# A change to a kernel

A Trainium2 kernel in raw Bass. Each change is traced through the code before it is run; then its result is given, and at the end why.

## The inputs

From the reference program:

~~~python
kernel_name = 'mk_decoder_postln_d1_seqx_r2_e2dfc6'
~~~

The reference program's inputs, by name, type and shape:

~~~text
x: float32 [2, 2048, 512]
ctx_1024: float32 [2, 77, 512]
mask_Bx1x1xS2_ff0: float32 [2, 1, 1, 77]
L0_attn_Wqkv: float32 [1536, 512]
L0_attn_Wout: float32 [512, 512]
L0_attn_bout: float32 [512]
L0_xattn_Wq: float32 [512, 512]
L0_xattn_bq: float32 [512]
L0_xattn_Wk: float32 [512, 512]
L0_xattn_bk: float32 [512]
L0_xattn_Wv: float32 [512, 512]
L0_xattn_bv: float32 [512]
L0_xattn_Wo: float32 [512, 512]
L0_xattn_bo: float32 [512]
L0_ffn_w1: float32 [8, 512, 256]
L0_ffn_b1: float32 [8, 256]
L0_ffn_w2: float32 [8, 256, 512]
L0_ffn_b2: float32 [8, 512]
L0_ffn_centroids: float32 [8, 512]
L0_ffn_w_route: float32 [8, 512]
~~~

## The kernel

This version passes the check below. Parts that the changes do not touch are left out, as marked.

~~~python
from contextlib import ExitStack
import concourse.bass as bass
from concourse import mybir
F32, F16, BF16 = mybir.dt.float32, mybir.dt.float16, mybir.dt.bfloat16
ALU, ACT, AX = mybir.AluOpType, mybir.ActivationFunctionType, mybir.AxisListType
B, T, D, H, DH = 2, 2048, 512, 16, 32
S2 = 77
E, DE = 8, 256
N = B * T
P = 128
KT = D // P
HG = P // DH
NG = H // HG
CH = 512
NC = N // CH
CPB = T // CH
TT = CH // P
FT = E * DE // P
EPS = 1e-5
NEG = -1e9
XS = 32.0
WS = 512.0
UN = 1.0 / (XS * WS)
QK = XS * XS
MASKED = -1e30
TERMS = ((0, 0), (1, 0), (0, 1))
class Count:
    def __init__(self, nc, stack, name, per):
        self.sem, self.per = stack.enter_context(nc.semaphore(name)), per
    def lead(self, engine, made=0):
        engine.sem_inc(self.sem, self.per - made)
    def at(self, lap, k):
        return (lap + 1) * self.per + k + 1
def sems(nc, stack, name, n):
    return [stack.enter_context(nc.semaphore(f"{name}{s}")) for s in range(n)]
# ... lines 36 to 41 left out
def project(nc, S, xT, wqkvT, ctxT, wk, wv, woutT, wq, wo, w1, w2, centroids, routeT, smalls, bk, bv, b2,
# ... lines 43 to 45 left out
    NB, NQ, NV, NU = 8, 4, 2, 2
    RAWS = 2
    KVC = B * S2
    half = lambda t: t.rearrange("p t n -> p (t n)")
# ... lines 50 to 55 left out
    NP = len(pieces)
# ... lines 57 to 60 left out
    ITEMS = []
# ... lines 62 to 69 left out
        who = "act" if ITEMS[n][0] == "key" else "dve"
        return who, sum(("act" if kind == "key" else "dve") == who for kind, _, _ in ITEMS[:n + 1])
    with ExitStack() as stack:
        sb = lambda *a: stack.enter_context(nc.sbuf_tensor(*a))
        sem = lambda name: stack.enter_context(nc.semaphore(name))
# ... lines 75 to 89 left out
        b2_raw, b2_lo = sb("b2_raw", [3 * DH, D], F32), sb("b2_lo", [3 * DH, D], F16)
# ... lines 91 to 102 left out
        prod_ready, hi_ready, dve_took, act_took = (sem(n) for n in (
            "prod_ready", "hi_ready", "dve_took", "act_took"))
        piece_hi, piece_lo = sem("piece_hi"), sem("piece_lo")
        b2_loaded, b2_ready = sem("b2_loaded"), sem("b2_ready")
        consts, squared, norm_ready, cent_ready, route_ready = (sem(n) for n in (
            "consts", "squared", "norm_ready", "cent_ready", "route_ready"))
# ... lines 109 to 240 left out
        def _(dve):
# ... lines 242 to 259 left out
            for u in range(NC):
# ... lines 261 to 269 left out
                for j in range(TT):
# ... lines 271 to 273 left out
                        dve.wait_ge(v_stored[k % NV], 16 * (k // NV))
                    nc.vector.tensor_scalar(v_out[:, k % NV], prod[:, n % NB], UN, None, ALU.mult).then_inc(dve_took, 1)
                if u == 1:
                    dve.wait_ge(squared, 1)
# ... lines 278 to 286 stand in the diff
                    dve.wait_ge(consts, 4)
                    nc.vector.tensor_copy(S["ident16"][:], S["ident"][:]).then_inc(b2_ready, 1)
                if u == 2:
                    dve.wait_ge(norm_ready, 1)
                    nc.vector.tensor_scalar(cent[:], cent[:], cent_rn[:], None, ALU.mult).then_inc(cent_ready, 1)
# ... lines 292 to 305 left out
                    nc.vector.tensor_scalar(S["route_p"][0][:], route_raw[:], WS, None,
                                            ALU.mult).then_inc(route_ready, 1)
                    dve.wait_ge(route_ready, 1)
                    nc.vector.scalar_tensor_tensor(S["route_p"][1][:], route_raw[:], WS, S["route_p"][0][:], ALU.mult,
                                                   ALU.subtract).then_inc(route_ready, 1)
        @block.tensor
        def _(pe):
            def product(n):
                if n >= NB:
                    who, count = taken(n - NB)
                    pe.wait_ge(act_took if who == "act" else dve_took, count)
                return prod[:, n % NB]
# ... lines 318 to 355 left out
def self_attention(nc, S, x_rows, q_parts, k_parts, v_rows, o_parts, inv_rows):
# ... lines 357 to 372 left out
    ADDS = [n for tiles in POOLED for n in tiles[1:]]
    NP = 5
# ... lines 375 to 389 left out
    SCALE = DH ** -0.5 / QK
# ... lines 391 to 412 left out
        lead = 0.0
# ... lines 414 to 457 left out
    with ExitStack() as stack:
        sb = lambda *a: stack.enter_context(nc.sbuf_tensor(*a))
# ... lines 460 to 467 left out
        ident = sb("ident_bf", [P, P], BF16)
# ... lines 469 to 485 left out
        made, const_ready, factors_ready = (stack.enter_context(nc.semaphore(s)) for s in
# ... lines 487 to 498 left out
        added = Count(nc, stack, "added", 2 * len(ADDS))
# ... lines 500 to 504 left out
        scaled = Count(nc, stack, "scaled", 2 * CPB)
# ... lines 506 to 803 left out
                aux(0, n)
            pe.wait_ge(factors_ready, 2)
            laps(pe, step)
def load_rows(sp, S, x_rows, o_parts, n):
# ... lines 808 to 819 stand in the diff
    AT_O = AT_PV + (HG + 1) * NG
    AT_TURN = [AT_PV + max(g * (HG + 1) - 1, 0) for g in range(NG)]
# ... lines 822 to 844 stand in the diff
    def turned(g):
        return W["work"][0:S2, g % 2].rearrange("p (h n) -> p h n", h=HG)
    def nth(uses, k):
        return uses[:k].count(uses[k])
    with ExitStack() as stack:
        sb = lambda *a: stack.enter_context(nc.sbuf_tensor(*a))
# ... lines 851 to 853 left out
        stats3, agg3, rstd3 = sb("stats3", [P, TT, 6], F32), sb("agg3", [P, TT, 2], F32), sb("rstd3", [P, TT], F32)
        smax, ssum = sb("smax", [P, TT, H], F32), sb("ssum", [P, TT, H], F32)
        square, rnorm = sb("square", [P, TT], F32), sb("rnorm", [P, TT], F32)
        logit, weight = sb("logit", [P, TT, E], F32), sb("weight", [P, TT, E], F32)
# ... lines 858 to 865 stand in the diff
            return Count(nc, stack, name, 2 * per)
        def sem(name):
            return stack.enter_context(nc.semaphore(name))
        x_loaded, oT_loaded, kv_loaded = S["x_loaded"], S["oT_loaded"], sem("kv_loaded")
        stored = sems(nc, stack, "stored", 2)
        w_loaded, cleared = sem("expert_w_loaded"), sem("cleared")
        c_ready = count("c_ready", NUSE)
        act_read = count("act_read", USES.count("act"))
        dve_read = count("dve_read", USES.count("dve"))
        hi_ready = count("hi_ready", TT + NG + TT)
        biased = count("biased", 2)
        summed, spread, varied = count("summed", 2 * TT), count("spread", 2 * TT), count("varied", 2)
# ... lines 878 to 892 stand in the diff
        def at(c, i, u, k):
# ... lines 894 to 899 stand in the diff
            def slot(i, u, with_chain=True, with_experts=True):
                for n, stage in enumerate(STAGES):
                    if with_chain:
                        chain(i, u, stage)
                    if with_experts and experts:
                        for f in range(FROM[n], FROM[n] + FILL[n]):
                            experts(i, u, f, *UNITS[f])
                if with_experts and finish:
                    finish(i, u)
            return slot
        def run(engine, slot, weights_used=False):
            slot(-1, 1, with_experts=False)
            if weights_used:
                engine.wait_ge(w_loaded, 16 * len(weights))
            with engine.Fori(0, LOOPED) as i:
                slot(i, 0)
                slot(i, 1)
            slot(LOOPED, 0)
            slot(LOOPED, 1, with_chain=False)
        def lead(engine, chain_counts, expert_counts):
            for c in chain_counts:
                c.lead(engine, made=c.per // 2)
            for c in expert_counts:
                c.lead(engine)
        @block.sync
        def _(sp):
# ... lines 926 to 932 left out
            def load_next(i, u):
                sp.wait_ge(dve_read.sem, at(dve_read, i, u, nth(USES, AT_O + TT - 1)))
                load_rows(sp, S, x_rows, o_parts, chunk(i, u) + 1)
                load_context(chunk(i, u) + 1)
            def store(i, u):
# ... lines 938 to 960 stand in the diff
            def root(var, c, width):
                nc.gpsimd.tensor_tensor(var, var, power[:, 0:width], ALU.pow).then_inc(c.sem, 1)
            def chain(i, u, stage):
                if stage == "out":
                    pool.wait_ge(x_loaded, 16 * (chunk(i, u) + 1))
                    add_row(W["bout_bc"], biased)
                    pool.wait_ge(varied.sem, at(varied, i, u, 0))
# ... lines 968 to 971 left out
                elif stage.startswith("scores"):
                    at_end = int(stage[-1])
                    for j in ([at_end - 1] if at_end else []) + ([at_end] if at_end == TT - 1 else []):
                        pool.wait_ge(inverted.sem, at(inverted, i, u, j))
                        nc.gpsimd.tensor_tensor(soft[:, j], soft[:, j], ssum[:, j, :].rearrange(
                            "p (h a) -> p h a", a=1).broadcast_to([P, H, S2]), ALU.mult).then_inc(probs_ready.sem, 1)
                elif stage == "out2":
                    pool.wait_ge(varied.sem, at(varied, i, u, 1))
                    root(rstd[:], rooted, TT)
                elif stage == "route":
                    pool.wait_ge(square_held.sem, at(square_held, i, u, 0))
                    nc.gpsimd.tensor_tensor(rnorm[:], square[:], power[:, 0:TT], ALU.pow).then_inc(norm_rooted.sem, 1)
# ... lines 984 to 1000 stand in the diff
                                             ACT.Copy, scale=XS).then_inc(hi_ready.sem, 1)
                elif stage == "query":
                    for o in range(KT):
                        bank = wait_product(i, u, AT_Q + o)
                        nc.scalar.activation(xq[:, o], bank, ACT.Identity, bias=W["bq_sb"][:, o:o + 1],
# ... lines 1006 to 1016 stand in the diff
                        bank = wait_product(i, u, AT_TURN[g] + h)
                        nc.scalar.activation(turned(g)[:, h], bank[0:S2], ACT.Copy).then_inc(act_read.sem, 1)
                elif stage.startswith("pv"):
                    g = int(stage[-1])
                    bank = wait_product(i, u, AT_VAL[g])
                    nc.scalar.activation(oT[:, 0, g], bank, ACT.Copy, scale=XS).then_inc(hi_ready.sem, 1)
                elif stage == "route":
                    for j in range(TT):
                        act.wait_ge(normed.sem, at(normed, i, u, TT + j))
                        nc.scalar.activation(soft[:].rearrange("p j h s -> p (j h s)")[:, j * D:(j + 1) * D],
                                             x2[p][:, j], ACT.Square,
                                             accum_out=square[:, j:j + 1]).then_inc(squared.sem, 1)
# ... lines 1029 to 1053 stand in the diff
                return cps[:, (u * NUSE + k) % CB]
            def lo_part(i, u, k, hi_index, dst, hi):
                bank = cps[:, (u * NUSE + k) % CB]
                if len(dst.shape) == 3:
                    bank = bank.rearrange("p (t n) -> p t n", t=KT)
                dve.wait_ge(hi_ready.sem, at(hi_ready, i, u, hi_index))
                nc.vector.scalar_tensor_tensor(dst, bank, XS, hi, ALU.mult, ALU.subtract).then_inc(dve_read.sem, 1)
            def spreads(rows, st, ag, rs, c, i, u, which, source, k0):
                c_sum, c_spread, c_var, _, _ = c
                for j in range(TT):
                    if j > 0:
                        dve.wait_ge(c_sum.sem, at(c_sum, i, u, which * TT + j - 1))
                    dve.wait_ge(source.sem, at(source, i, u, k0 + j))
                    nc.vector.bn_stats(st[:, j], rows[:, j]).then_inc(c_sum.sem, 1)
                    if j > 0:
                        nc.vector.bn_aggr(ag[:, j - 1], st[:, j - 1]).then_inc(c_spread.sem, 1)
                dve.wait_ge(c_sum.sem, at(c_sum, i, u, which * TT + TT - 1))
                dve.wait_ge(c_spread.sem, at(c_spread, i, u, which * TT + TT - 2))
                nc.vector.tensor_scalar(rs[:, 0:TT - 1], ag[:, 0:TT - 1, 1], EPS, None, ALU.add)
                nc.vector.bn_aggr(ag[:, TT - 1], st[:, TT - 1]).then_inc(c_spread.sem, 1)
                dve.wait_ge(c_spread.sem, at(c_spread, i, u, which * TT + TT - 1))
                nc.vector.tensor_scalar(rs[:, TT - 1:TT], ag[:, TT - 1:TT, 1], EPS, None,
                                        ALU.add).then_inc(c_var.sem, 1)
# ... lines 1077 to 1083 left out
            def softmax_start(i, u, j):
                for h in range(HG):
                    bank = wait_product(i, u, AT_S + j * HG + h)
                    nc.vector.scalar_tensor_tensor(
                        soft[:, j].rearrange("p (g h) s -> p g h s", h=HG)[:, :, h],
                        bank[:, 0:NG * S2].rearrange("p (g s) -> p g s", g=NG), SCALE,
                        mask_sb[:].rearrange("p (a s) -> p a s", a=1).broadcast_to([P, NG, S2]), ALU.mult,
                        ALU.add).then_inc(dve_read.sem, 1)
# ... lines 1092 to 1100 stand in the diff
                if stage == "out":
                    dve.wait_ge(biased.sem, at(biased, i, u, 0))
                    for j in range(TT):
                        bank = wait_product(i, u, AT_OUT + j)
                        nc.vector.scalar_tensor_tensor(x1[:, j], bank, UN, x1[:, j], ALU.mult,
                                                       ALU.add).then_inc(dve_read.sem, 1)
# ... lines 1107 to 1109 left out
                elif stage == "turn1":
                    for j in range(TT):
                        cols = slice(j * P, (j + 1) * P)
# ... lines 1113 to 1127 left out
                elif stage == "out2":
                    dve.wait_ge(biased.sem, at(biased, i, u, 1))
                    dve.wait_ge(stored[p], stored_at(i + u))
                    for j in range(TT):
                        bank = wait_product(i, u, AT_O + j)
                        nc.vector.scalar_tensor_tensor(x2[p][:, j], bank, UN, x1[:, j], ALU.mult,
                                                       ALU.add).then_inc(dve_read.sem, 1)
                    spreads(x2[p], stats, agg, rstd, chain_norm, i, u, 1, dve_read, nth(USES, AT_O))
                elif stage == "norm2":
                    norm(x2[p], agg, rstd, chain_norm, i, u, 1)
# ... lines 1138 to 1163 stand in the diff
                                                ALU.is_ge).then_inc(routed.sem, 1)
                    dve.wait_ge(routed.sem, at(routed, i, u, 7))
                    nc.vector.tensor_tensor(logit[:], logit[:], top[:, :, 0:1].broadcast_to([P, TT, E]),
                                            ALU.subtract).then_inc(routed.sem, 1)
                elif stage == "gate":
                    dve.wait_ge(gate_exped.sem, at(gate_exped, i, u, 0))
                    nc.vector.tensor_tensor(weight[:], weight[:], chosen[:], ALU.mult).then_inc(routed.sem, 1)
                    dve.wait_ge(routed.sem, at(routed, i, u, 9))
                    nc.vector.reduce_sum(gsum[:], weight[:], AX.X).then_inc(routed.sem, 1)
                    dve.wait_ge(routed.sem, at(routed, i, u, 10))
                    nc.vector.reciprocal(gsum[:], gsum[:]).then_inc(routed.sem, 1)
                    dve.wait_ge(routed.sem, at(routed, i, u, 11))
# ... lines 1176 to 1211 stand in the diff
        def _(pe):
            lead(pe, (c_ready,), (f_ready,))
            def chain_bank(i, u, k):
                if k >= CB:
                    who = USES[k - CB]
                    c, n = (act_read if who == "act" else dve_read), nth(USES, k - CB)
                else:
                    who = USES[NUSE + k - CB]
                    c = act_read if who == "act" else dve_read
                    n = nth(USES, NUSE + k - CB) - c.per // 2
# ... lines 1222 to 1232 stand in the diff
                    last = nc.tensor.matmul(bank, lhs(a, t), rhs(b, t), start=(n == 0), stop=(n == len(steps) - 1))
                return last
            def chain(i, u, stage):
                p = parity(u)
                if stage in ("out", "out2"):
                    if stage == "out":
                        pe.wait_ge(oT_loaded, 16 * (chunk(i, u) + 1))
                        k0, w = AT_OUT, W["wout_p"]
                    else:
                        pe.wait_ge(dve_read.sem, at(dve_read, i, u, nth(USES, AT_O - 1)))
                        k0, w = AT_O, W["wo_p"]
# ... lines 1244 to 1247 left out
                elif stage in ("turn1", "turn2"):
                    k0, src, done = (AT_T1, x1, 0) if stage == "turn1" else (AT_T2, x2[p], TT)
# ... lines 1250 to 1262 left out
                elif stage.startswith("scores"):
# ... lines 1264 to 1268 left out
                    for g in range(NG):
                        for h, bank in enumerate(banks):
                            rows = slice(h * DH, (h + 1) * DH)
                            last = nc.tensor.matmul(bank[:, g * S2:(g + 1) * S2], xq[rows, g, j * P:(j + 1) * P],
# ... lines 1273 to 1275 left out
                elif stage.startswith("probs"):
                    g = int(stage[-1])
                    pe.wait_ge(probs_ready.sem, at(probs_ready, i, u, TT - 1))
                    for h in range(HG):
                        bank = chain_bank(i, u, AT_TURN[g] + h)
                        for j in range(TT):
                            last = nc.tensor.transpose(bank[0:S2, j * P:(j + 1) * P], soft[:, j, g * HG + h], ident[:])
                        last.then_inc(c_ready.sem, 1)
                elif stage.startswith("pv"):
                    g = int(stage[-1])
                    bank = chain_bank(i, u, AT_VAL[g])
                    pe.wait_ge(act_read.sem, at(act_read, i, u, nth(USES, AT_TURN[g] + HG - 1)))
                    for h in range(HG):
                        f = (g * HG + h) * DH
                        last = nc.tensor.matmul(bank[h * DH:(h + 1) * DH], vals[:, f:f + DH], turned(g)[:, h],
                                                start=True, stop=True)
# ... lines 1292 to 1325 stand in the diff
    dram = lambda name, shape, dt: nc.dram_tensor(name, shape, dt).ap()
    q_parts, k_parts, o_parts = (dram(n, [2, D, N], F16) for n in ("q_parts", "k_parts", "o_parts"))
    v_rows = dram("v_rows", [N, D], F32)
# ... lines 1329 to 1334 stand in the diff
                  (S["bq_sb"][:], bq), (S["b1_sb"][:], b1)]
# ... lines 1336 to 1342 stand in the diff
                            ("power", [P, H], F32), ("bout_bc", [P, D], F32), ("bo_bc", [P, D], F32),
                            ("bq_sb", [P, KT], F32), ("b1_sb", [P, FT], F32), ("b2_parts", [3 * DH, D], F16), ("ident16", [P, P], F16)):
        S[name] = stack.enter_context(nc.sbuf_tensor("keep_" + name, shape, dt))
    for name, shape in (("wout_p", [P, KT, D]), ("wq_p", [P, KT, D]), ("wo_p", [P, KT, D]),
                        ("route_p", [P, KT, 2 * E])):
        S[name] = [stack.enter_context(nc.sbuf_tensor(f"{name}_{s}", shape, F16)) for s in ("hi", "lo")]
# ... lines 1349 to 1355 stand in the diff
            W[name] = stack.enter_context(nc.sbuf_tensor(name, shape, dt))
# ... lines 1357 to 1372 stand in the diff
def kernel(**inputs):
    import numpy as np
    import concourse.bacc as bacc
    from concourse.bass_utils import run_bass_kernel_spmd
    a = {k: np.asarray(inputs[k]) for k in _INPUTS}
    arrays = {
        "x_rows": a["x"].reshape(N, D), "xT": a["x"].reshape(N, D).T, "ctxT": a["ctx_1024"].reshape(B * S2, D).T,
        "mask": a["mask_Bx1x1xS2_ff0"], "wqkvT": a["L0_attn_Wqkv"].T, "woutT": a["L0_attn_Wout"].T,
        "bout": a["L0_attn_bout"], "wq": a["L0_xattn_Wq"], "bq": a["L0_xattn_bq"].reshape(KT, P).T,
        "wk": a["L0_xattn_Wk"], "bk": a["L0_xattn_bk"].reshape(KT, P).T, "wv": a["L0_xattn_Wv"],
        "bv": a["L0_xattn_bv"], "wo": a["L0_xattn_Wo"],
        "bo": a["L0_xattn_bo"], "w1": a["L0_ffn_w1"], "b1": a["L0_ffn_b1"].reshape(FT, P).T, "w2": a["L0_ffn_w2"],
# ... lines 1385 to 1391 stand in the diff
    r = run_bass_kernel_spmd(nc, [{f"{k}_in": v for k, v in arrays.items()}], core_ids=[0])
    return r.results[0]["out"].reshape(B, T, D)
~~~

## The check

Each version is built for the chip and then run in the instruction-level simulator with its race detector on. The run must end, and the outputs must be finite and agree with the reference within bounds. A version can fail by a data race, a semaphore race, a deadlock, NaN or inf, wrong values, a read of memory that it has not written, or a refusal by the build. The simulator fills memory that was never written with NaN and refuses most reads of bytes that still belong to an earlier tile.

## Change 1, to the kernel above

~~~diff
--- before.py
+++ after.py
@@ -278,9 +278,9 @@
                     nc.vector.tensor_scalar(cent_ss[:], cent_ss[:], 1e-24, None, ALU.max).then_inc(squared, 1)
                 if u == 3:
                     dve.wait_ge(b2_loaded, 48)
-                    nc.vector.tensor_scalar(S["b2_parts"][:], b2_raw[:], XS, None, ALU.mult).then_inc(b2_ready, 1)
+                    nc.vector.tensor_scalar(S["b2_parts"][:], b2_raw[:], WS, None, ALU.mult).then_inc(b2_ready, 1)
                     dve.wait_ge(b2_ready, 1)
-                    nc.vector.scalar_tensor_tensor(b2_lo[:], b2_raw[:], XS, S["b2_parts"][:], ALU.mult,
+                    nc.vector.scalar_tensor_tensor(b2_lo[:], b2_raw[:], WS, S["b2_parts"][:], ALU.mult,
                                                    ALU.subtract).then_inc(b2_ready, 1)
                     dve.wait_ge(b2_ready, 2)
                     nc.vector.tensor_copy(S["b2_parts"][DH:2 * DH], b2_lo[DH:2 * DH]).then_inc(b2_ready, 1)
@@ -808,12 +808,12 @@
     rows = bass.ds(n * CH, CH)
     sp.dma_start(S["x1"][:], x_rows[rows, :].rearrange("(j p) d -> p j d", p=P)).then_inc(S["x_loaded"], 16)
     sp.dma_start(S["oT"][:], o_parts[:, :, rows].rearrange("s (t p) n -> p s t n", p=P)).then_inc(S["oT_loaded"], 16)
-def chains(nc, W, S, weights, x_rows, o_parts, mask, k_ctx, v_ctx, out):
+def chains(nc, W, S, weights, x_rows, o_parts, mask, k_ctx, v_ctx, gate_rows, out):
     SCALE = DH ** -0.5
     GS = XS
     USES = (["dve"] * TT + ["dve"] * TT + ["act"] * KT + ["dve"] * (TT * HG)
             + ["act"] * HG + (["act"] * HG + ["dve"]) * (NG - 1) + ["dve"] + ["dve"] * TT + ["dve"] * TT
-            + ["dve"] + ["act"])
+            + ["dve"] * 2)
     AT_OUT, AT_T1, AT_Q = 0, TT, 2 * TT
     AT_S = AT_Q + KT
     AT_PV = AT_S + TT * HG
@@ -822,23 +822,29 @@
     AT_VAL = [AT_TURN[g + 1] + HG for g in range(NG - 1)] + [AT_O - 1]
     AT_T2 = AT_O + TT
     AT_R = AT_T2 + TT
-    AT_G = AT_R + 1
     NUSE, CB, FB = len(USES), 4, 4
-    UNITS = []
-    for e in range(E + 1):
-        UNITS += [("hidden", e, n) for n in range(2) if e < E]
-        UNITS += [("bias", 0, j) for j in range(TT) if e == 1] + [("expert", e - 1, j) for j in range(TT) if e > 0]
+    UNITS = [("hidden", 0, n) for n in range(2)] + [("turn", 0, r) for r in range(2)]
+    UNITS += [("hidden", 0, n) for n in range(2, FT)]
+    UNITS += [("out", q, j) for j in range(TT) for q in range(KT)]
     NUNIT = len(UNITS)
-    F_USES = ["act" if kind == "hidden" else "dve" for kind, _, _ in UNITS]
-    assert 2 * NUSE % CB == 0 and 2 * NUNIT % FB == 0
-    PLAN = [("out", 1), ("norm1", 2), ("turn1", 4), ("query", 1), ("scores0", 3), ("scores1", 6), ("scores2", 6),
-            ("scores3", 6), ("probs0", 0), ("probs1", 1), ("pv0", 1), ("probs2", 0), ("pv1", 1), ("probs3", 0),
-            ("pv2", 3), ("pv3", 1), ("out2", 6), ("norm2", 3), ("turn2", 2), ("route", 5), ("gate", 0)]
+    F_AT, F_USES = [], []
+    for kind, q, _ in UNITS:
+        F_USES += [] if kind == "out" and q else ["dve" if kind == "out" else "act"]
+        F_AT.append(len(F_USES) - 1)
+    NF = len(F_USES)
+    H_AT = [F_AT[UNITS.index(("hidden", 0, n))] for n in range(FT)]
+    T_AT = [F_AT[UNITS.index(("turn", 0, r))] for r in range(2)]
+    assert NUSE % 2 == 0 and 2 * NUSE % CB == 0 and 2 * NF % FB == 0
+    PLAN = [("out", 1), ("norm1", 4), ("turn1", 1), ("query", 0), ("scores0", 2), ("scores1", 4), ("scores2", 4),
+            ("scores3", 4), ("probs0", 0), ("probs1", 1), ("pv0", 1), ("probs2", 0), ("pv1", 1), ("probs3", 0),
+            ("pv2", 1), ("pv3", 1), ("out2", 4), ("norm2", 2), ("turn2", 1), ("route", 2), ("gate", 0)]
     STAGES, FILL = zip(*PLAN)
     assert sum(FILL) == NUNIT
     FROM = [sum(FILL[:n]) for n in range(len(FILL))]
     LOOPED = (NC - 2) // 2
-    x1, x2, x2T, oT, soft, hT, hidden = (W[k] for k in ("x1", "x2", "x2T", "oT", "soft", "hT", "hidden"))
+    assert FROM[STAGES.index("turn2")] > UNITS.index(("hidden", 0, FT - 1))
+    x1, x2, x2T, oT, soft, hT, hidden, gate_bc = (
+        W[k] for k in ("x1", "x2", "x2T", "oT", "soft", "hT", "hidden", "gate_bc"))
     x1T = W["work"][:, 0].bitcast(F16).rearrange("p (s t n) -> p s t n", s=2, t=KT)
     xq = W["work"][:, 1].rearrange("p (t n) -> p t n", t=KT)
     ident, power = W["ident"], W["power"]
@@ -858,8 +864,7 @@
         top, chosen, gsum = sb("top", [P, TT, 8], F32), sb("chosen", [P, TT, E], F32), sb("gsum", [P, TT], F32)
         gates = sb("gates", [P, TT, E], F32)
         gate_parts = sb("gate_parts", [P, TT, 3, DH], F16)
-        gates_un = [sb(f"gates_un{a}", [P, TT, E], F32) for a in range(2)]
-        gT = [sb(f"gT{a}", [3 * DH, TT, P], F16) for a in range(2)]
+        gT, gT_rows = sb("gT", [3 * DH, TT, P], F16), sb("gT_rows", [E, CH], F32)
         cps = stack.enter_context(nc.psum_tensor("cps", [P, CB, CH], F32))
         fps = stack.enter_context(nc.psum_tensor("fps", [P, FB, CH], F32))
         def count(name, per):
@@ -878,15 +883,16 @@
         rooted = count("rooted", 2)
         normed = count("normed", 2 * TT)
         masked = count("masked", 1)
-        smaxed, negated, exped = count("smaxed", TT), count("negated", TT), count("exped", TT)
-        inverted, probs_ready = count("inverted", TT), count("probs_ready", TT)
+        smaxed, shifted, exped = count("smaxed", TT), count("shifted", TT), count("exped", TT)
+        ssummed, inverted, probs_ready = count("ssummed", TT), count("inverted", TT), count("probs_ready", TT)
         squared, square_held, norm_rooted = count("squared", TT), count("square_held", 1), count("norm_rooted", 1)
         routed = count("routed", 15)
-        gate_exped, gated = count("gate_exped", 1), count("gated", 1)
-        f_ready = count("f_ready", NUNIT)
-        gelu_done = count("gelu_done", 2 * E)
-        h_hi, h_lo = count("h_hi", 2 * E), count("h_lo", 2 * E)
-        added = count("acc_added", TT * (E + 1))
+        gate_exped = count("gate_exped", 1)
+        f_ready = count("f_ready", NF)
+        f_act_read, added = count("f_act_read", F_USES.count("act")), count("acc_added", TT)
+        gates_stored, gates_spread = sem("gates_stored"), sems(nc, stack, "gates_spread", 2)
+        scaled = count("scaled", FT)
+        h_hi, h_lo = count("h_hi", FT), count("h_lo", FT)
         summed3, spread3, varied3 = count("summed3", TT), count("spread3", TT), count("varied3", 1)
         rooted3, normed3 = count("rooted3", 1), count("normed3", TT)
         block = stack.enter_context(nc.Block())
@@ -894,6 +900,10 @@
             return c.at(i, u * (c.per // 2) + k)
         def chunk(i, u):
             return 2 * i + u + 1
+        def late_tile(kind, q, n):
+            if kind == "hidden":
+                return n - 2
+            return FT - 2 + q if kind == "out" and n == 0 and q < 2 else -1
         def parity(u):
             return 1 - u
         def program(chain, experts=None, finish=None):
@@ -938,23 +948,32 @@
                 sp.wait_ge(normed3.sem, at(normed3, i, u, TT - 1))
                 sp.dma_start(out[bass.ds((chunk(i, u) - 1) * CH, CH), :].rearrange("(j p) d -> p j d", p=P),
                              x2[u][:]).then_inc(stored[u], 16)
+            def spread_gates(i, u):
+                sp.wait_ge(f_act_read.sem, at(f_act_read, i, u, nth(F_USES, T_AT[1])))
+                sp.dma_start(gate_rows[u], gT_rows[:]).then_inc(gates_stored, 16)
+                sp.wait_ge(gates_stored, 16 * (2 * i + u + 1))
+                for e in range(E):
+                    sp.wait_ge(scaled.sem, at(scaled, i, u, 2 * (e - 2) + 1))
+                    sp.dma_start(gate_bc[:, e % 2], gate_rows[u, e].partition_broadcast(P)).then_inc(
+                        gates_spread[e % 2], 16)
             start_stored(sp, stored)
             load_context(0)
             for dst, src in weights:
                 sp.dma_start(dst, src).then_inc(w_loaded, 16)
             load_next(-1, 1)
-            with sp.Fori(0, LOOPED) as i:
-                for u in range(2):
-                    load_next(i, u)
-                    store(i, u)
-            store(LOOPED, 0)
+            for n in range(NC):
+                spread_gates(n // 2, n % 2)
+                if n > 0:
+                    store((n - 1) // 2, (n - 1) % 2)
+                if n < NC - 2:
+                    load_next(n // 2, n % 2)
             store(LOOPED, 1)
             for s in stored:
                 sp.wait_ge(s, stored_at(NC // 2))
         @block.gpsimd
         def _(pool):
             nc.gpsimd.memset(gate_parts[:], 0.0).then_inc(cleared, 1)
-            lead(pool, (biased, rooted, probs_ready, norm_rooted), (rooted3,))
+            lead(pool, (biased, rooted, probs_ready, norm_rooted), (rooted3, scaled))
             def add_row(row, c):
                 nc.gpsimd.tensor_tensor(x1[:], x1[:], row[:].rearrange("p (a n) -> p a n", a=1).broadcast_to(
                     [P, TT, D]), ALU.add).then_inc(c.sem, 1)
@@ -984,17 +1003,24 @@
             def finish(i, u):
                 pool.wait_ge(varied3.sem, at(varied3, i, u, 0))
                 root(rstd3[:], rooted3, TT)
-            run(pool, program(chain, finish=finish))
+            def experts(i, u, f, kind, q, n):
+                if kind == "hidden":
+                    e = n // 2
+                    pool.wait_ge(gates_spread[e % 2], 16 * (E // 2 * (2 * i + u) + e // 2 + 1))
+                    pool.wait_ge(f_act_read.sem, at(f_act_read, i, u, nth(F_USES, H_AT[n])))
+                    nc.gpsimd.tensor_tensor(hidden[:, n % 4], hidden[:, n % 4], gate_bc[:, e % 2],
+                                            ALU.mult).then_inc(scaled.sem, 1)
+            run(pool, program(chain, experts, finish))
         @block.scalar
         def _(act):
-            lead(act, (act_read, hi_ready, exped, squared, gate_exped), (gelu_done, h_hi))
+            lead(act, (act_read, hi_ready, exped, squared, gate_exped), (f_act_read, h_hi))
             def wait_product(i, u, k):
                 act.wait_ge(c_ready.sem, at(c_ready, i, u, k))
                 return cps[:, (u * NUSE + k) % CB]
             def chain(i, u, stage):
                 p = parity(u)
                 if stage in ("turn1", "turn2"):
-                    k0, dst = (AT_T1, x1T) if stage == "turn1" else (AT_T2, x2T[p])
+                    k0, dst = (AT_T1, x1T) if stage == "turn1" else (AT_T2, x2T)
                     for j in range(TT):
                         bank = wait_product(i, u, k0 + j)
                         nc.scalar.activation(dst[:, 0, :, j * P:(j + 1) * P], bank.rearrange("p (t n) -> p t n", t=KT),
@@ -1006,11 +1032,8 @@
                                              scale=UN).then_inc(act_read.sem, 1)
                 elif stage.startswith("scores"):
                     j = int(stage[-1])
-                    act.wait_ge(negated.sem, at(negated, i, u, j))
-                    for h in range(H):
-                        last = nc.scalar.activation(soft[:, j, h], soft[:, j, h], ACT.Exp, bias=smax[:, j, h:h + 1],
-                                                    accum_out=ssum[:, j, h:h + 1])
-                    last.then_inc(exped.sem, 1)
+                    act.wait_ge(shifted.sem, at(shifted, i, u, j))
+                    nc.scalar.activation(soft[:, j], soft[:, j], ACT.Exp).then_inc(exped.sem, 1)
                 elif stage.startswith("probs"):
                     g = int(stage[-1])
                     for h in range(HG):
@@ -1029,25 +1052,28 @@
                 elif stage == "gate":
                     act.wait_ge(routed.sem, at(routed, i, u, 8))
                     nc.scalar.activation(weight[:], logit[:], ACT.Exp).then_inc(gate_exped.sem, 1)
-                    bank = wait_product(i, u, AT_G)
-                    nc.scalar.activation(gT[p][:], bank[0:3 * DH].rearrange("e (j n) -> e j n", j=TT),
-                                         ACT.Copy).then_inc(act_read.sem, 1)
-            def experts(i, u, f, kind, e, j):
-                if kind == "hidden":
-                    n = 2 * e + j
-                    act.wait_ge(f_ready.sem, at(f_ready, i, u, f))
-                    act.wait_ge(h_lo.sem, at(h_lo, i, u, n - 2))
-                    nc.scalar.activation(hidden[:, n % 2], fps[:, (u * NUNIT + f) % FB], ACT.Gelu,
-                                         bias=W["b1_sb"][:, n:n + 1], scale=UN).then_inc(gelu_done.sem, 1)
-                    act.wait_ge(gelu_done.sem, at(gelu_done, i, u, n))
-                    if j == 0:
-                        act.wait_ge(f_ready.sem, at(f_ready, i, u, UNITS.index(("expert", e - 2, TT - 1)) if e >= 2
-                                                    else UNITS.index(("expert", E + e - 2, TT - 1)) - NUNIT))
-                    nc.scalar.activation(hT[:, 0, e % 2, j], hidden[:, n % 2], ACT.Copy, scale=XS).then_inc(h_hi.sem, 1)
+            def experts(i, u, f, kind, q, n):
+                bank = fps[:, (u * NF + F_AT[f]) % FB]
+                if kind == "turn":
+                    act.wait_ge(f_ready.sem, at(f_ready, i, u, F_AT[f]))
+                    if n == 0:
+                        nc.scalar.activation(gT[:], bank[0:3 * DH].rearrange("e (j n) -> e j n", j=TT),
+                                             ACT.Copy).then_inc(f_act_read.sem, 1)
+                    else:
+                        nc.scalar.activation(gT_rows[:], bank[0:E], ACT.Copy).then_inc(f_act_read.sem, 1)
+                elif kind == "hidden":
+                    act.wait_ge(f_ready.sem, at(f_ready, i, u, F_AT[f]))
+                    act.wait_ge(h_lo.sem, at(h_lo, i, u, n - 4))
+                    nc.scalar.activation(hidden[:, n % 4], bank, ACT.Gelu, bias=W["b1_sb"][:, n:n + 1],
+                                         scale=UN).then_inc(f_act_read.sem, 1)
+                late = late_tile(kind, q, n)
+                if late >= 0:
+                    act.wait_ge(scaled.sem, at(scaled, i, u, late))
+                    nc.scalar.activation(hT[:, 0, late], hidden[:, late % 4], ACT.Copy).then_inc(h_hi.sem, 1)
             run(act, program(chain, experts))
         @block.vector
         def _(dve):
-            lead(dve, (dve_read, summed, spread, varied, normed, masked, smaxed, negated, inverted,
+            lead(dve, (dve_read, summed, spread, varied, normed, masked, smaxed, shifted, ssummed, inverted,
                        square_held, routed), (h_lo, added, summed3, spread3, varied3, normed3))
             def wait_product(i, u, k):
                 dve.wait_ge(c_ready.sem, at(c_ready, i, u, k))
@@ -1092,9 +1118,12 @@
                 dve.wait_ge(dve_read.sem, at(dve_read, i, u, nth(USES, AT_S + j * HG + HG - 1)))
                 nc.vector.reduce_max(smax[:, j], soft[:, j], AX.X).then_inc(smaxed.sem, 1)
                 dve.wait_ge(smaxed.sem, at(smaxed, i, u, j))
-                nc.vector.tensor_scalar(smax[:, j], smax[:, j], -1.0, None, ALU.mult).then_inc(negated.sem, 1)
+                nc.vector.tensor_tensor(soft[:, j], soft[:, j], smax[:, j].rearrange("p (h a) -> p h a", a=1)
+                                        .broadcast_to([P, H, S2]), ALU.subtract).then_inc(shifted.sem, 1)
             def softmax_end(i, u, j):
                 dve.wait_ge(exped.sem, at(exped, i, u, j))
+                nc.vector.reduce_sum(ssum[:, j], soft[:, j], AX.X).then_inc(ssummed.sem, 1)
+                dve.wait_ge(ssummed.sem, at(ssummed, i, u, j))
                 nc.vector.reciprocal(ssum[:, j], ssum[:, j]).then_inc(inverted.sem, 1)
             def chain(i, u, stage):
                 p = parity(u)
@@ -1138,26 +1167,30 @@
                 elif stage == "turn2":
                     for j in range(TT):
                         cols = slice(j * P, (j + 1) * P)
-                        lo_part(i, u, AT_T2 + j, TT + NG + j, x2T[p][:, 1, :, cols], x2T[p][:, 0, :, cols])
+                        lo_part(i, u, AT_T2 + j, TT + NG + j, x2T[:, 1, :, cols], x2T[:, 0, :, cols])
                 elif stage == "route":
                     dve.wait_ge(squared.sem, at(squared, i, u, TT - 1))
                     nc.vector.tensor_scalar(square[:], square[:], 1e-24, None, ALU.max).then_inc(square_held.sem, 1)
                     dve.wait_ge(norm_rooted.sem, at(norm_rooted, i, u, 0))
-                    bank = wait_product(i, u, AT_R)[:, 0:TT * 2 * E].rearrange("p (j n) -> p j n", j=TT)
-                    wide = lambda a: a.rearrange("p (j a) -> p j a", a=1).broadcast_to([P, TT, E])
-                    nc.vector.scalar_tensor_tensor(weight[:], bank[:, :, 0:E], UN, wide(rnorm[:]), ALU.mult,
-                                                   ALU.mult).then_inc(routed.sem, 1)
-                    dve.wait_ge(routed.sem, at(routed, i, u, 0))
                     half = TT // 2
-                    nc.vector.scalar_tensor_tensor(logit[:, 0:half], bank[:, 0:half, E:2 * E], UN, weight[:, 0:half],
-                                                   ALU.mult, ALU.add).then_inc(routed.sem, 1)
-                    dve.wait_ge(routed.sem, at(routed, i, u, 1))
-                    nc.vector.scalar_tensor_tensor(logit[:, half:], bank[:, half:, E:2 * E], UN, weight[:, half:],
-                                                   ALU.mult, ALU.add).then_inc(dve_read.sem, 1)
+                    banks = [wait_product(i, u, AT_R + r)[:, 0:half * 2 * E].rearrange("p (j n) -> p j n", j=half)
+                             for r in range(2)]
+                    wide = lambda a: a.rearrange("p (j a) -> p j a", a=1).broadcast_to([P, half, E])
+                    for r, bank in enumerate(banks):
+                        rows = slice(r * half, (r + 1) * half)
+                        nc.vector.scalar_tensor_tensor(weight[:, rows], bank[:, :, 0:E], UN, wide(rnorm[:, rows]),
+                                                       ALU.mult, ALU.mult).then_inc(routed.sem, 1)
+                    for r, bank in enumerate(banks):
+                        rows = slice(r * half, (r + 1) * half)
+                        dve.wait_ge(routed.sem, at(routed, i, u, r))
+                        if r > 0:
+                            dve.wait_ge(dve_read.sem, at(dve_read, i, u, nth(USES, AT_R)))
+                        nc.vector.scalar_tensor_tensor(logit[:, rows], bank[:, :, E:2 * E], UN, weight[:, rows],
+                                                       ALU.mult, ALU.add).then_inc(dve_read.sem, 1)
                     for r, step in ((0, 4), (half, 7)):
                         for j in range(r, r + half):
                             nc.vector.max(top[:, j], logit[:, j]).then_inc(routed.sem, 1)
-                        dve.wait_ge(dve_read.sem, at(dve_read, i, u, nth(USES, AT_R)))
+                        dve.wait_ge(dve_read.sem, at(dve_read, i, u, nth(USES, AT_R + 1)))
                         dve.wait_ge(routed.sem, at(routed, i, u, step - 1))
                         nc.vector.tensor_tensor(chosen[:, r:r + half], logit[:, r:r + half],
                                                 top[:, r:r + half, 1:2].broadcast_to([P, half, E]),
@@ -1176,36 +1209,26 @@
                     wide = gsum[:].rearrange("p (j a) -> p j a", a=1).broadcast_to([P, TT, E])
                     nc.vector.scalar_tensor_tensor(gates[:], weight[:], GS, wide, ALU.mult,
                                                    ALU.mult).then_inc(routed.sem, 1)
-                    nc.vector.scalar_tensor_tensor(gates_un[p][:], weight[:], UN, wide, ALU.mult,
-                                                   ALU.mult).then_inc(gated.sem, 1)
                     dve.wait_ge(routed.sem, at(routed, i, u, 12))
                     nc.vector.tensor_copy(gate_parts[:, :, 0, 0:E], gates[:])
                     nc.vector.tensor_copy(gate_parts[:, :, 1, 0:E], gates[:]).then_inc(routed.sem, 1)
                     dve.wait_ge(routed.sem, at(routed, i, u, 13))
                     nc.vector.tensor_tensor(gate_parts[:, :, 2, 0:E], gates[:], gate_parts[:, :, 0, 0:E],
                                             ALU.subtract).then_inc(routed.sem, 1)
-            def experts(i, u, f, kind, e, j):
-                bank = fps[:, (u * NUNIT + f) % FB]
-                q = u
-                if kind == "hidden":
-                    n = 2 * e + j
-                    dve.wait_ge(h_hi.sem, at(h_hi, i, u, n))
-                    nc.vector.scalar_tensor_tensor(hT[:, 1, e % 2, j], hidden[:, n % 2], XS, hT[:, 0, e % 2, j],
-                                                   ALU.mult, ALU.subtract).then_inc(h_lo.sem, 1)
-                    return
-                dve.wait_ge(f_ready.sem, at(f_ready, i, u, f))
-                if kind == "bias":
-                    nc.vector.scalar_tensor_tensor(x2[q][:, j], bank, 1.0 / (GS * XS), x2[q][:, j], ALU.mult,
-                                                   ALU.add).then_inc(added.sem, 1)
-                else:
-                    dve.wait_ge(added.sem, at(added, i, u, e * TT + j))
-                    nc.vector.scalar_tensor_tensor(x2[q][:, j], bank, gates_un[q][:, j, e:e + 1], x2[q][:, j],
+            def experts(i, u, f, kind, q, n):
+                late = late_tile(kind, q, n)
+                if late >= 0:
+                    dve.wait_ge(h_hi.sem, at(h_hi, i, u, late))
+                    nc.vector.tensor_tensor(hT[:, 1, late], hidden[:, late % 4], hT[:, 0, late],
+                                            ALU.subtract).then_inc(h_lo.sem, 1)
+                if kind == "out" and q == KT - 1:
+                    dve.wait_ge(f_ready.sem, at(f_ready, i, u, F_AT[f]))
+                    nc.vector.scalar_tensor_tensor(x2[u][:, n], fps[:, (u * NF + F_AT[f]) % FB], UN, x2[u][:, n],
                                                    ALU.mult, ALU.add).then_inc(added.sem, 1)
             def finish(i, u):
                 c = summed3, spread3, varied3, rooted3, normed3
-                spreads(x2[u], stats3, agg3, rstd3, c, i, u, 0, added, E * TT)
+                spreads(x2[u], stats3, agg3, rstd3, c, i, u, 0, added, 0)
                 norm(x2[u], agg3, rstd3, c, i, u, 0)
-            gated.lead(dve, made=1)
             dve.wait_ge(cleared, 1)
             run(dve, program(chain, experts, finish))
         @block.tensor
@@ -1222,11 +1245,12 @@
                 pe.wait_ge(c.sem, at(c, i, u, n))
                 return cps[:, (u * NUSE + k) % CB]
             def experts_bank(i, u, f):
-                who = F_USES[f - FB]
-                c = gelu_done if who == "act" else added
-                n = nth(F_USES, (f - FB) % NUNIT) - (0 if f >= FB else c.per // 2)
+                use = F_AT[f]
+                who = F_USES[use - FB]
+                c = f_act_read if who == "act" else added
+                n = nth(F_USES, (use - FB) % NF) - (0 if use >= FB else c.per // 2)
                 pe.wait_ge(c.sem, at(c, i, u, n))
-                return fps[:, (u * NUNIT + f) % FB]
+                return fps[:, (u * NF + use) % FB]
             def product(bank, lhs, rhs, tiles):
                 steps = [(t, a, b) for t in range(tiles) for a, b in TERMS]
                 for n, (t, a, b) in enumerate(steps):
@@ -1292,34 +1316,47 @@
                     last.then_inc(c_ready.sem, 1)
                 elif stage == "route":
                     pe.wait_ge(dve_read.sem, at(dve_read, i, u, nth(USES, AT_T2 + TT - 1)))
-                    bank = chain_bank(i, u, AT_R)
+                    half = TT // 2
+                    for r in range(2):
+                        bank = chain_bank(i, u, AT_R + r)
+                        for j in range(half):
+                            cols = slice((r * half + j) * P, (r * half + j + 1) * P)
+                            last = product(bank[:, j * 2 * E:(j + 1) * 2 * E], lambda a, t: x2T[:, a, t, cols],
+                                           lambda b, t: W["route_p"][b][:, t], KT)
+                        last.then_inc(c_ready.sem, 1)
+            def experts(i, u, f, kind, q, n):
+                if kind == "turn":
+                    pe.wait_ge(routed.sem, at(routed, i, u, 14 - routed.per // 2))
+                    bank = experts_bank(i, u, f)
                     for j in range(TT):
-                        last = product(bank[:, j * 2 * E:(j + 1) * 2 * E],
-                                       lambda a, t: x2T[p][:, a, t, j * P:(j + 1) * P],
-                                       lambda b, t: W["route_p"][b][:, t], KT)
-                    last.then_inc(c_ready.sem, 1)
-                elif stage == "gate":
-                    pe.wait_ge(routed.sem, at(routed, i, u, 14))
-                    bank = chain_bank(i, u, AT_G)
-                    for j in range(TT):
-                        last = nc.tensor.matmul(bank[0:3 * DH, j * P:(j + 1) * P],
-                                                gate_parts[:, j].rearrange("p a e -> p (a e)"), W["ident16"][:],
-                                                start=True, stop=True)
-                    last.then_inc(c_ready.sem, 1)
-            def experts(i, u, f, kind, e, j):
-                bank = experts_bank(i, u, f)
-                if kind == "bias":
-                    pe.wait_ge(act_read.sem, at(act_read, i, u, nth(USES, AT_G) - act_read.per // 2))
-                    last = nc.tensor.matmul(bank, gT[u][:, j], W["b2_parts"][:], start=True, stop=True)
+                        cols = slice(j * P, (j + 1) * P)
+                        if n == 0:
+                            last = nc.tensor.matmul(bank[0:3 * DH, cols], gate_parts[:, j].rearrange("p a e -> p (a e)"),
+                                                    W["ident16"][:], start=True, stop=True)
+                        else:
+                            last = nc.tensor.transpose(bank[0:E, cols], gates[:, j], ident[:])
+                    last.then_inc(f_ready.sem, 1)
                 elif kind == "hidden":
-                    n = 2 * e + j
-                    last = product(bank, lambda a, t: W["w1_p"][a][:, t, n * P:(n + 1) * P],
-                                   lambda b, t: x2T[u][:, b, t], KT)
+                    bank = experts_bank(i, u, f)
+                    product(bank, lambda a, t: W["w1_p"][a][:, t, n * P:(n + 1) * P],
+                            lambda b, t: x2T[:, b, t], KT).then_inc(f_ready.sem, 1)
                 else:
-                    pe.wait_ge(h_lo.sem, at(h_lo, i, u, 2 * e + 1))
-                    last = product(bank, lambda a, t: hT[:, a, e % 2, t, j * P:(j + 1) * P],
-                                   lambda b, t: W["w2_p"][b][:, 2 * e + t], DE // P)
-                last.then_inc(f_ready.sem, 1)
+                    cols = slice(n * P, (n + 1) * P)
+                    if q == 0:
+                        if n == 0:
+                            pe.wait_ge(f_act_read.sem, at(f_act_read, i, u, nth(F_USES, T_AT[0])))
+                        bank = experts_bank(i, u, f)
+                        nc.tensor.matmul(bank, gT[:, n], W["b2_parts"][:], start=True, stop=False)
+                    else:
+                        bank = fps[:, (u * NF + F_AT[f]) % FB]
+                    if n == 0:
+                        pe.wait_ge(h_lo.sem, at(h_lo, i, u, q * KT + KT - 1))
+                    for m in range(q * KT, (q + 1) * KT):
+                        for a, b in TERMS:
+                            last = nc.tensor.matmul(bank, hT[:, a, m, cols], W["w2_p"][b][:, m], start=False,
+                                                    stop=(m == FT - 1 and (a, b) == TERMS[-1]))
+                    if q == KT - 1:
+                        last.then_inc(f_ready.sem, 1)
             run(pe, program(chain, experts), weights_used=True)
 def layer(nc, x_rows, xT, ctxT, mask, wqkvT, woutT, bout, wq, bq, wk, bk, wv, bv, wo, bo, w1, b1, w2, b2, centroids,
           routeT, out):
@@ -1329,6 +1366,7 @@
     inv_rows = dram("inv_rows", [2, HG, CH], F32)
     w_parts = dram("w_parts", [2 * KT, P, 2, KT * D], F16)
     k_ctx, v_ctx = dram("k_ctx", [B, P, NG * S2], F32), dram("v_ctx", [B, S2, D], F32)
+    gate_rows = dram("gate_rows", [2, E, CH], F32)
     with ExitStack() as stack:
         S = lasting(nc, stack)
         smalls = [(S["bout_bc"][:], bout.partition_broadcast(P)), (S["bo_bc"][:], bo.partition_broadcast(P)),
@@ -1336,7 +1374,7 @@
         project(nc, S, xT, wqkvT, ctxT, wk, wv, woutT, wq, wo, w1, w2, centroids, routeT, smalls, bk, bv, b2,
                 q_parts, k_parts, v_rows, w_parts, k_ctx, v_ctx)
         self_attention(nc, S, x_rows, q_parts, k_parts, v_rows, o_parts, inv_rows)
-        second_half(nc, S, x_rows, o_parts, mask, w_parts, k_ctx, v_ctx, out)
+        second_half(nc, S, x_rows, o_parts, mask, w_parts, k_ctx, v_ctx, gate_rows, out)
 def lasting(nc, stack):
     S = {}
     for name, shape, dt in (("x1", [P, TT, D], F32), ("oT", [P, 2, KT, CH], F16), ("ident", [P, P], F32),
@@ -1349,7 +1387,7 @@
     for name in ("x_loaded", "oT_loaded"):
         S[name] = stack.enter_context(nc.semaphore("half_" + name))
     return S
-def second_half(nc, S, x_rows, o_parts, mask, w_parts, k_ctx, v_ctx, out):
+def second_half(nc, S, x_rows, o_parts, mask, w_parts, k_ctx, v_ctx, gate_rows, out):
     with ExitStack() as stack:
         W = dict(S)
         def resident(name, shape, dt):
@@ -1357,16 +1395,17 @@
         for name, shape in (("w1_p", [P, KT, E * DE]), ("w2_p", [P, FT, D])):
             W[name] = [stack.enter_context(nc.sbuf_tensor(f"{name}_{s}", shape, F16)) for s in ("hi", "lo")]
         resident("work", [P, 2, TT * D], F32)
-        for name, shape, dt in (("x2", [P, TT, D], F32), ("x2T", [P, 2, KT, CH], F16)):
-            W[name] = [stack.enter_context(nc.sbuf_tensor(f"{name}_{a}", shape, dt)) for a in range(2)]
+        W["x2"] = [stack.enter_context(nc.sbuf_tensor(f"x2_{a}", [P, TT, D], F32)) for a in range(2)]
+        resident("x2T", [P, 2, KT, CH], F16)
         resident("soft", [P, TT, H, S2], F32)
-        resident("hidden", [P, 2, CH], F32)
-        resident("hT", [P, 2, 2, 2, CH], F16)
+        resident("hidden", [P, 4, CH], F32)
+        resident("hT", [P, 2, FT, CH], F16)
+        resident("gate_bc", [P, 2, CH], F32)
         cols = lambda t: t.rearrange("p t n -> p (t n)")
         weights = [(part[:, t], w_parts[t, :, s]) for t in range(KT) for s, part in enumerate(W["w1_p"])]
         weights += [(cols(part[:, n * KT:(n + 1) * KT]), w_parts[KT + n, :, s])
                     for n in range(FT // KT) for s, part in enumerate(W["w2_p"])]
-        chains(nc, W, S, weights, x_rows, o_parts, mask, k_ctx, v_ctx, out)
+        chains(nc, W, S, weights, x_rows, o_parts, mask, k_ctx, v_ctx, gate_rows, out)
 _INPUTS = ["x", "ctx_1024", "mask_Bx1x1xS2_ff0", "L0_attn_Wqkv", "L0_attn_Wout", "L0_attn_bout", "L0_xattn_Wq",
            "L0_xattn_bq", "L0_xattn_Wk", "L0_xattn_bk", "L0_xattn_Wv", "L0_xattn_bv", "L0_xattn_Wo", "L0_xattn_bo",
            "L0_ffn_w1", "L0_ffn_b1", "L0_ffn_w2", "L0_ffn_b2", "L0_ffn_centroids", "L0_ffn_w_route"]
@@ -1385,7 +1424,7 @@
         "b2": a["L0_ffn_b2"], "centroids": a["L0_ffn_centroids"], "routeT": a["L0_ffn_w_route"].T,
     }
     arrays = {k: np.ascontiguousarray(v) for k, v in arrays.items()}
-    nc = bacc.Bacc("TRN2", target_bir_lowering=False, num_devices=1)
+    nc = bacc.Bacc("TRN2", target_bir_lowering=False, num_devices=1, dynamic_dma_scratch_size=1024)
     handles = {k: nc.dram_tensor(f"{k}_in", v.shape, F32, kind="ExternalInput").ap() for k, v in arrays.items()}
     out = nc.dram_tensor("out", [N, D], F32, kind="ExternalOutput").ap()
     layer(nc, out=out, **handles)
~~~

### Trace

1. Hunks in order.
 - b2 parts are scaled by WS instead of XS.
 - `USES` ends in two "dve" uses, `AT_G` goes, and UNITS/F_AT/F_USES/PLAN are rebuilt.
 - `gates_un` goes. `gT` becomes single, `gT_rows` is new, and new counts appear (shifted, ssummed, f_act_read, scaled).
 - `late_tile` is new. SP gains `spread_gates` and a static loop.
 - Pool gains experts (multiply by `gate_bc`). ACT and DVE get new experts and a new softmax.
 - The route uses two banks. PE accumulates all experts in one bank per row tile.
 - DRAM `gate_rows` is new, `x2T` becomes single, `hidden` has 4 slots, `hT` 16 tiles, and the DMA scratch is 1024.

2. Unit counts. FT = 16, so there are 2+2+14 = 18 units before "out", and 16 out units: 34. FILL accumulates 1, 5, 6, 6, 8, 12, 16, 20, 20, 21, 22, 22, 23, 23, 24, 25, 29, 31, 32, 34, 34, so the assertion holds. NF = 16+2+4 = 22 and 44 % 4 = 0. NUSE = 4+4+4+16+4+15+1+4+4+2 = 58 and 116 % 4 = 0. `FROM` of turn2 is 31, above 17.

3. PSUM banks of `fps`. Hidden 0, 1 take uses 0, 1; turns 2, 3; hidden 2..15 uses 4..17; outs 18..21. For use 0, `F_USES[-4]` is "dve", nth gives 0, minus `added.per // 2` = 4: the previous slot's first add. Use 18 waits for act use 14. The four out units of a row tile share one bank; `start=True` stands only on the bias matmul, and no other unit enters that bank between. The PSUM page of the Trainium skill says that flag clears the bits of the bank, and the other matmuls then accumulate or overwrite by the bits, so the sum is right.

4. Do the scales agree? `gates` carries 32 and b2_parts 512, so the bias product is 32·512. `hidden` times gate_bc carries 32, and hT hi is `ACT.Copy` without a scale against w2 at 512. DVE applies UN = 1/(32·512). They agree, and hT lo is `hidden - hT hi`.

5. Counts in the route. Weights give routed 0, 1; maxima 2, 3; `is_ge` 4; maxima 5, 6; `is_ge` 7; subtract 8; gate 9..14. The waits `step - 1` (3, 6), 7, 8 and 12, 13 match. Both logit writes increment dve_read as uses AT_R and AT_R+1. PE's turn waits 14 − 15 = −1; in the first slot that is 30, reached by a lead of 15 plus 15 real increments.

6. Could x2T now be overwritten early? ACT's turn2 writes follow `wait_product(... AT_T2 ...)`. PE issues those transposes after hidden 15 (unit 17, scores3), and the Trainium skill's tensor-engine page has matmuls complete in program order. DVE's lo write waits on hi_ready. Ordered.

7. Hidden slots. ACT writes `hidden[:, n % 4]` after h_lo n−4; DVE's h_lo follows h_hi, which follows scaled, so Pool's in-place multiply and both reads are finished. Trips: n = 0 in the first slot waits 29 against a lead of 32; n = 4 (unit 6) waits h_lo 0 from unit 4; n = 15 (unit 17) waits h_lo 11 from unit 15. Tiles 14, 15 come at units 18, 19, before PE's q = 3 wait at unit 21. Old hT reads are covered by ACT's f_ready wait for hidden 2, which counts past the previous outs.

8. Gate spread. The first store waits for f_act_read of turn 1, then `gates_stored` reaches 16(n+1) before any broadcast. gate_bc slot 0 at e = 0 waits scaled index −3 (tile 13, expert 6). At e = 7 it waits tile 11. Pool waits 16·(4n + e//2 + 1) on the parity's own semaphore, and the next increment of that semaphore is issued only after tiles of e are scaled.

9. Deadlock on SP? Order is spread(n), store(n−1), load_next(n). DVE's out2 in slot n needs store(n−1), behind spread(n), whose last wait is tile 11 = unit 13, in scores2, ahead of out2. Pool's hidden 0 (stage out) waits for ACT's turn 1 (unit 3, norm1). Pool's chain part of "out" has already run, and PE and ACT reach unit 3 without later Pool work. Loads run n = 0..5, reaching chunk 7; stores cover chunks 0..6 in the loop and `store(LOOPED, 1)` chunk 7.

10. Does Pool's scores3 block its experts? It waits `inverted` TT−1 before scaling tiles 12..15 as far as unit 17, and DVE's unit 18 in scores3 waits on that chain. This closes if DVE calls `softmax_end` for the last row tile in its scores3 chain; that call stands in left-out lines. Pool's `at_end == TT - 1` wording fits that placement but does not prove it.

11. Softmax. DVE's maximum, then smaxed, then a broadcast subtract, ACT's single Exp, `reduce_sum`, ssummed, reciprocal. Each step is waited for; Pool's multiply follows inverted and so follows the sum's read. The in-place operations here, each with its output on the same SBUF view as its input, are legal for DVE, ACT and Pool. The fp32 transpose of `gates` by `ident` writes 8 partitions.

12. Space, bytes per partition. Lasting: 8192+8192+512+64+2048+2048+16+64+1024+256+24576+256 = 47248. Second half: 65536+16384+16384+8192+19712+8192+32768+4096 = 171264. Sum 218512. Printed small tiles: stats3, agg3, rstd3 96+32+16; smax, ssum 512; square, rnorm 32; logit, weight 256; top, chosen, gsum 272; gates 128; gate_parts 768; gT 1024; gT_rows 2048: 5184. That is 223696. The limit is a little under 229376 − 1024 = 228352 if the scratch argument counts bytes per partition, leaving about 4,500. The left-out tiles at 851–853 (context keys about 1232, values 2048, mask 308, statistics near 144) come to roughly 3732 if single. It fits narrowly; a full sum cannot be formed.

13. Weighing. No printed line shows an unordered pair or a wrong count. The riskiest access is the rewritten gate_bc, closed by SP's wait on `scaled` before each broadcast. The remaining risks are the narrow SBUF space and the unseen softmax_end placement. The forecast is a pass.

Verdict before the run: it passes the check (chance of passing: 77 in 100).

### Result

The version passed the check.

## Why change 1 passed

A near version deadlocked:

~~~text
DeadlockException: Deadlock detected!
simulate(): machine quiescent with 7 timeline(s) still parked — deadlock:
  Core 0: ACT waits for PL, PL waits for SP, SP waits for ACT.
  The program has branches, so an instruction said to be still to come may never run.
  Core 0: ACT is stuck at I-14759 (Activation, kernel.py:1072): scaled (Sem210) is 32 and must be >= 33. PL I-14256 (TensorTensor, kernel.py:1011) would add 1, but comes 1 instruction after I-21132, where PL is stuck; 63 more instructions would add to it.
[cut]
~~~

From that version to this one:

~~~diff
--- before.py
+++ after.py
@@ -903,6 +903,6 @@
         def late_tile(kind, q, n):
             if kind == "hidden":
-                return n - 1
-            return FT - 1 if (kind, q, n) == ("out", 0, 0) else -1
+                return n - 2
+            return FT - 2 + q if kind == "out" and n == 0 and q < 2 else -1
         def parity(u):
             return 1 - u
~~~

The most fragile place is the loop through three in-order streams at the start of a slot. Pool's multiply of hidden 0 waits on `gates_spread`. SP broadcasts the gates only after `sp.wait_ge(f_act_read.sem, at(f_act_read, i, u, nth(F_USES, T_AT[1])))`. ACT makes that increment at the second gate-turn unit, 3. So ACT must not need any scaled tile of that slot before unit 3 is done.

`return n - 2` keeps this right: hidden 0 and 1 give −2 and −1, and ACT first waits on `scaled` at hidden 2, unit 4, after both turns. The tail then needs tiles 14 and 15 at units 18 and 19, as the second return gives.

The near version has `return n - 1`. Hidden 1, unit 1, then asks for tile 0. `at(scaled, 0, 0, 0)` is 32 + 0 + 1 = 33 against the lead of 32: exactly the message's "scaled (Sem210) is 32 and must be >= 33". Pool is stuck one instruction before the multiply that would add 1, likely at `gates_spread`; SP likely at `f_act_read`, which the cut text does not show. ACT cannot reach unit 3.

The deciding rule comes from the code's waits and is confirmed by the message: no engine's stream may wait on work that depends on its own later instruction.

On a chip. No chip run of this version is shown, and a pass in the simulator leaves that open.

The trace in hindsight. Step 9 decided it: it follows Pool's hidden 0 to ACT's turn 1 at unit 3 and says ACT gets there "without later Pool work". That is true, but it does not name `late_tile`, the line that makes it so; step 7 only uses its result, tile 0 at unit 4.

Step 10 is false in "before scaling tiles 12..15 as far as unit 17": scores3 holds units 16 to 19, and from n = 2 on hidden n stands at unit n + 2, so only tiles 14 and 15 come after that chain wait. Tiles 12 and 13 are units 14 and 15, in scores2.

Steps 10 and 12 rested on left-out lines, the `softmax_end` placement and some tiles. The pass settles that the version builds within space and does not deadlock there in the simulator.

To carry over. When a change delays one stage of a software pipeline, run each engine's unit order from the first trip and check that no wait precedes, on the same engine, the instruction that feeds the chain which meets that wait, including chains that go through a DMA queue.
